# A change to a kernel

A Trainium2 kernel in raw Bass. Each change is traced through the code before it is run; then its result is given, and at the end why.

## The inputs

From the reference program:

~~~python
kernel_name = 'mk_dlrm_tower_d1_rec_r8_bd5c98'
~~~

The reference program's inputs, by name, type and shape:

~~~text
dense_ctx: float32 [2048, 16]
ids: int32 [2048, 26]
tbl_0: float32 [125000, 32]
tbl_1: float32 [1250, 32]
tbl_2: float32 [125000, 32]
tbl_3: float32 [12500, 32]
tbl_4: float32 [1250, 32]
tbl_5: float32 [125000, 32]
tbl_6: float32 [12500, 32]
tbl_7: float32 [12500, 32]
tbl_8: float32 [12500, 32]
tbl_9: float32 [1000, 32]
tbl_10: float32 [12500, 32]
tbl_11: float32 [1250, 32]
tbl_12: float32 [1000, 32]
tbl_13: float32 [12500, 32]
tbl_14: float32 [1250, 32]
tbl_15: float32 [125000, 32]
tbl_16: float32 [1000, 32]
tbl_17: float32 [1000, 32]
tbl_18: float32 [1250, 32]
tbl_19: float32 [1250, 32]
tbl_20: float32 [125000, 32]
tbl_21: float32 [1250, 32]
tbl_22: float32 [1250, 32]
tbl_23: float32 [1000, 32]
tbl_24: float32 [125000, 32]
tbl_25: float32 [1250, 32]
W_top1: float32 [272, 512]
b_top1: float32 [512]
W_top2: float32 [512, 256]
b_top2: float32 [256]
W_top3: float32 [256, 1]
L0_rec_W1: float32 [128, 26, 26]
L0_rec_b1: float32 [128]
L0_rec_W2: float32 [128, 128, 26]
L0_rec_b2: float32 [128]
~~~

## The kernel

This version passes the check below. Lines that stand in the diff are not repeated here, as marked.

~~~python
import concourse.bass as bass
from concourse import mybir
from contextlib import ExitStack
F32 = mybir.dt.float32
ALU = mybir.AluOpType
ACT = mybir.ActivationFunctionType
P = 128
# ... lines 8 to 14 stand in the diff
STEPS = P // G
HALF = STEPS // 2
BANK_STEPS = 4
BANKS_PER_HALF = HALF // BANK_STEPS
BANKS_PER_TILE = 2 * BANKS_PER_HALF
NA, NB_, NC = 9, 9, 8
A0, B0, C0 = 0, 9, 18
OFF_AB = [2 * sum(NA - x for x in range(d)) for d in range(NA)]
WITHIN_AB = NA * (NA + 1)
OFF_C = [WITHIN_AB + sum(NC - x for x in range(d)) for d in range(NC)]
WITHIN = WITHIN_AB + NC * (NC + 1) // 2
CROSS = NA * NB_
SECOND = CROSS + FIELDS
COLS = WITHIN + SECOND
ONE = FIELDS
FIELDS1 = FIELDS + 1
SECOND_FROM = 3
SECOND_FIELDS = FIELDS1 - SECOND_FROM
KEPT = NC + 1
ROW_B = NA * FIELDS
WID_B = FIELDS - B0
# ... lines 36 to 43 stand in the diff
        def sb(name, shape, dt=F32):
            return ctx.enter_context(nc.sbuf_tensor(name, shape, dt))
        def sem(name):
            return ctx.enter_context(nc.semaphore(name))
        ids_all = sb("ids_all", [P, TILES, FIELDS], mybir.dt.int32)
        ids_now = sb("ids_now", [P, TILES_PER_BLOCK, FIELDS], mybir.dt.int32)
        rows = [sb(f"rows{i}", [P, FIELDS * EMB]) for i in range(2)]
        raw = sb("raw", [P, STEPS, FIELDS])
        pairs = [sb(f"pairs{i}", [P, HALF, COLS]) for i in range(2)]
        diag = [sb(f"diag{i}", [P, HALF, FIELDS1, G]) for i in range(2)]
# ... lines 54 to 61 stand in the diff
        top2 = sb("top2", [P, TOP1 // P, TOP2])
        top3 = sb("top3", [P, TOP2 // P])
        bias = sb("bias", [P, 2])
# ... lines 65 to 89 stand in the diff
        w2_loaded = sem("w2_loaded")
        dense_loaded = sem("dense_loaded")
        small_loaded = sem("small_loaded")
        identity_ready = sem("identity_ready")
        identity_ones = sem("identity_ones")
        consts_ready = sem("consts_ready")
        pair_w_ready = sem("pair_w_ready")
        pair_w_raw = sem("pair_w_raw")
        ring_filled = sem("ring_filled")
        ring_emptied = sem("ring_emptied")
        wide_step = sem("wide_step")
        wide_ready = sem("wide_ready")
        gathered = [sem(f"gathered{i}") for i in range(2)]
        tiles_begun = sem("tiles_begun")
        rows_free = sem("rows_free")
        raw_ready = sem("raw_ready")
# ... lines 106 to 111 stand in the diff
        mlp_copied = sem("mlp_copied")
        y_stored = sem("y_stored")
        w2_jobs = [range(j, min(j + 4, FIELDS)) for j in range(0, FIELDS, 4)]
        dense_jobs = [range(t, t + 4) for t in range(0, TILES, 4)]
# ... lines 116 to 127 stand in the diff
            by_lane = ids.rearrange("(n t g) f -> g t n f", g=G, t=STEPS)
# ... lines 129 to 135 stand in the diff
            for dst, src in (
                (bias[:, 0:1], b1.rearrange("(p o) -> p o", o=1)),
                (bias[:, 1:2], b2.rearrange("(p o) -> p o", o=1)),
                (bias_top1[:, :], b_top1.rearrange("(m p) -> p m", p=P)),
                (bias_top2[:, :], b_top2.rearrange("(m p) -> p m", p=P)),
                (top3[:, :], w_top3.rearrange("(m p) o -> p (m o)", p=P)),
                (top1[:, :, :], w_top1[0:H1 + H2, :].rearrange("(m p) n -> p m n", p=P)),
                (top1_dense[:, :], w_top1[H1 + H2:H1 + H2 + DENSE, :]),
# ... lines 144 to 151 stand in the diff
            nc.gpsimd.memset(identity[:, :], 1.0).then_inc(identity_ones, 1)
            pool.wait_ge(identity_ones, 1)
            nc.gpsimd.affine_select(out=identity[:, :], in_=identity[:, :], compare_op=ALU.is_equal,
# ... lines 155 to 163 stand in the diff
                    pool.sem_inc(tiles_begun, 1)
                    for f in range(FIELDS):
                        nc.gpsimd.indirect_dma_start(
# ... lines 167 to 175 stand in the diff
            dve.wait_ge(consts_ready, 3)
            for h in range(2):
# ... lines 178 to 185 stand in the diff
                    pair_w[:, at:at + n * wid].rearrange("p (l m) -> p l m", m=wid),
                    lm[:, l0:l0 + n, m0:FIELDS], ml[:, l0:l0 + n, m0:FIELDS], ALU.add).then_inc(pair_w_raw, 1)
            dve.wait_ge(pair_w_raw, 3)
            for l0, n, wid, at in ((A0, NA, FIELDS, 0), (B0, NB_, WID_B, ROW_B), (C0, NC, NC, ROW_C)):
                first = l0 * (FIELDS + 1)
                nc.vector.tensor_copy(pair_w[:, at:at + (wid + 1) * (n - 1) + 1:wid + 1],
                                      w1_rows[:, first:first + (FIELDS + 1) * (n - 1) + 1:FIELDS + 1]
                                      ).then_inc(pair_w_ready, 1)
            dve.wait_ge(pair_w_ready, 3)
            nc.vector.tensor_copy(sums[:, ONE, :], pair_w[:, :]).then_inc(wide_step, 1)
            steps = [1]
            def settle():
                dve.wait_ge(wide_step, steps[0])
# ... lines 199 to 293 stand in the diff
                    pe.wait_ge(ring_emptied, n - len(ring) + 1)
                return ring[n % len(ring)]
            pe.wait_ge(w2_loaded, 16)
            for n, job in enumerate(w2_jobs):
                bank = take_bank(n)
                for x, j in enumerate(job):
                    ins = nc.tensor.transpose(bank[:, P * x:P * (x + 1)], w2_rows[:, :, j], identity[:, :])
                ins.then_inc(ring_filled, 1)
            pe.wait_ge(pair_w_ready, 3)
            for j in range(FIELDS):
                bank = take_bank(SUMS_FROM + j)
# ... lines 305 to 391 stand in the diff
            for n, job in enumerate(w2_jobs):
                bank = filled(n)
                nc.scalar.copy(w2_t[:, job[0]:job[-1] + 1, :],
                               bank[:, 0:P * len(job)].rearrange("p (j h) -> p j h", h=P)).then_inc(ring_emptied, 1)
# ... lines 396 to 420 stand in the diff
                        acc_first[n % 2][0:WITHIN, 0:BANK_STEPS * FIELDS1 * G].rearrange(
                            "p (t j g) -> p t j g", j=FIELDS1, g=G)).then_inc(triples_copied, 1)
                    nc.scalar.copy(
                        trip2[0:SECOND, :, tokens].rearrange("p j (t g) -> p t j g", g=G),
# ... lines 425 to 446 stand in the diff
    import numpy as _np
    import concourse.bacc as _bacc
    from concourse import mybir as _mybir
    from concourse.bass_utils import run_bass_kernel_spmd as _run
    nc = _bacc.Bacc("TRN2", target_bir_lowering=False, num_devices=1)
    arrays, args = {}, []
    for name in _INS:
        a = _np.ascontiguousarray(inputs[name])
        arrays[f"in_{name}"] = a
        args.append(nc.dram_tensor(f"in_{name}", a.shape, _mybir.dt.from_np(a.dtype), kind="ExternalInput").ap())
    y = nc.dram_tensor("out_y", (TOKENS, 1), _mybir.dt.float32, kind="ExternalOutput").ap()
    build(nc, args[0], args[1], args[2:2 + FIELDS], *args[2 + FIELDS:], y)
    r = _run(nc, [arrays], core_ids=[0])
    return r.results[0]["out_y"]
~~~

## The check

Each version is built for the chip and then run in the instruction-level simulator with its race detector on. The run must end, and the outputs must be finite and agree with the reference within bounds. A version can fail by a data race, a semaphore race, a deadlock, NaN or inf, wrong values, a read of memory that it has not written, or a refusal by the build. The simulator fills memory that was never written with NaN and refuses most reads of bytes that still belong to an earlier tile.

## Change 1, to the kernel above

~~~diff
--- before.py
+++ after.py
@@ -8,7 +8,7 @@
 TOKENS, FIELDS, EMB, DENSE = 2048, 26, 32, 16
 H1, H2, TOP1, TOP2 = 128, 128, 512, 256
 TILES = TOKENS // P
-TILES_PER_BLOCK = 4
+TILES_PER_BLOCK = 2
 BLOCKS = TILES // TILES_PER_BLOCK
 BLOCK = TILES_PER_BLOCK * P
 G = P // EMB
@@ -36,8 +36,12 @@
 ROW_C = ROW_B + NB_ * WID_B
 PAIRS = ROW_C + NC * NC
 W = PAIRS + 1
-ONE2, ONE1, FIRST1 = NC, NC + 1, NC + 2
-SLOTS = NC + 2 + NC
+MIXED = NA + NB_
+GRAM_FIELDS = NC - 1
+GRAM = GRAM_FIELDS * MIXED
+ALL2 = SECOND + MIXED
+ONE2, ONE1, SLOT_GRAM = NC, NC + 1, NC + 2
+SLOTS = NC + 3
 def build(nc, dense_ctx, ids, tables, w_top1, b_top1, w_top2, b_top2, w_top3, w1, b1, w2, b2, out):
     ctx = ExitStack()
     with ctx:
@@ -54,8 +58,10 @@
         trip1 = sb("trip1", [P, FIELDS1, BLOCK])
         trip2 = sb("trip2", [P, KEPT, BLOCK])
         weights1 = sb("weights1", [P, FIELDS1, P])
+        gram = sb("gram", [P, BLOCK])
         weights2 = sb("weights2", [P, SLOTS, P])
         pair_w = sb("pair_w", [P, W])
+        w1_rows = sb("w1_rows", [P, FIELDS * FIELDS])
         identity = sb("identity", [P, P])
         top1 = sb("top1", [P, 2, TOP1])
         top1_dense = sb("top1_dense", [DENSE, TOP1])
@@ -65,25 +71,24 @@
         bias_top1 = sb("bias_top1", [P, TOP1 // P])
         bias_top2 = sb("bias_top2", [P, TOP2 // P])
         dense_rows = sb("dense_rows", [P, TILES, DENSE])
-        dense_t = sb("dense_t", [DENSE, TOKENS])
-        y_all = sb("y_all", [1, TOKENS])
-        late = sb("late", [P, 8 * BLOCK])
+        late = sb("late", [P, max(FIELDS1 * WITHIN, 8 * BLOCK)])
         z = late[:, 0:2 * BLOCK].rearrange("p (m n) -> p m n", n=BLOCK)
         hid1 = late[:, 2 * BLOCK:6 * BLOCK].rearrange("p (m n) -> p m n", n=BLOCK)
         hid2 = late[:, 6 * BLOCK:8 * BLOCK].rearrange("p (m n) -> p m n", n=BLOCK)
         wide1 = late[:, 0:FIELDS1 * WITHIN].rearrange("p (j c) -> p j c", c=WITHIN)
-        wide2 = sb("wide2", [P, SLOTS, SECOND])
-        w2_rows = trip2[:, :, :].rearrange("p j n -> p (j n)")[:, 0:H1 * FIELDS].rearrange(
+        wide2 = sb("wide2", [P, SLOTS, GRAM])
+        w2_rows = pairs[1][:, :, :].rearrange("p t c -> p (t c)")[:, 0:H1 * FIELDS].rearrange(
             "p (i j) -> p i j", j=FIELDS)
         w2_t = weights1[:, 0:FIELDS, :]
-        w1_rows = trip2[:, :, :].rearrange("p j n -> p (j n)")[:, H1 * FIELDS:H1 * FIELDS + FIELDS * FIELDS]
-        sums_flat = trip1[:, :, :].rearrange("p j n -> p (j n)")[:, 0:FIELDS1 * W]
-        sums = sums_flat.rearrange("p (j c) -> p j c", c=W)
+        sums_flat = sb("sums", [P, FIELDS1 * W])
+        sums = sums_flat[:, :].rearrange("p (j c) -> p j c", c=W)
+        y_all = sums_flat[0:1, 0:TOKENS]
+        dense_t = sums_flat[0:DENSE, TOKENS:2 * TOKENS]
         acc_first = [ctx.enter_context(nc.psum_tensor(f"acc_first{i}", [P, 512], F32)) for i in range(2)]
         acc_second = [ctx.enter_context(nc.psum_tensor(f"acc_second{i}", [P, 512], F32)) for i in range(2)]
         acc_z = [ctx.enter_context(nc.psum_tensor(f"acc_z{i}", [P, 512], F32)) for i in range(2)]
         acc_mlp = [ctx.enter_context(nc.psum_tensor(f"acc_mlp{i}", [P, 512], F32)) for i in range(2)]
-        ring = acc_first + acc_second
+        ring = acc_z + acc_mlp
         ids_loaded = sem("ids_loaded")
         ids_copied = sem("ids_copied")
         w1_loaded = sem("w1_loaded")
@@ -106,6 +111,7 @@
         half_ready = sem("half_ready")
         triples_done = sem("triples_done")
         triples_copied = sem("triples_copied")
+        gram_ready = sem("gram_ready")
         z_done = sem("z_done")
         z_copied = sem("z_copied")
         mlp_done = sem("mlp_done")
@@ -116,12 +122,15 @@
         wide1_jobs = [range(j, min(j + 4, FIELDS1)) for j in range(0, FIELDS1, 4)]
         wide2_jobs = [range(j, min(j + 4, SLOTS)) for j in range(0, SLOTS, 4)]
         SUMS_FROM = len(w2_jobs)
-        DENSE_FROM = SUMS_FROM + FIELDS
-        WIDE1_FROM = DENSE_FROM + len(dense_jobs)
+        WIDE1_FROM = SUMS_FROM + FIELDS
         WIDE2_FROM = WIDE1_FROM + len(wide1_jobs)
-        JOBS = WIDE2_FROM + len(wide2_jobs)
+        DENSE_FROM = WIDE2_FROM + len(wide2_jobs)
+        JOBS = DENSE_FROM + len(dense_jobs)
         MLP_BANKS = TOP1 // P + TOP2 // P + 1
         HALF_STEPS = G + 1 + NA + NC + 1
+        def wait_for(eng, semaphore, value):
+            if not isinstance(value, int) or value > 0:
+                eng.wait_ge(semaphore, value)
         block = ctx.enter_context(nc.Block())
         @block.sync
         def _(sp):
@@ -129,7 +138,7 @@
             for g in range(G):
                 sp.dma_start(ids_all[EMB * g:EMB * (g + 1), :, :], by_lane[g]).then_inc(ids_loaded, 16)
             sp.dma_start(w2_rows, w2).then_inc(w2_loaded, 16)
-            sp.dma_start(w1_rows, w1.rearrange("i l m -> i (l m)")).then_inc(w1_loaded, 16)
+            sp.dma_start(w1_rows[:, :], w1.rearrange("i l m -> i (l m)")).then_inc(w1_loaded, 16)
             sp.dma_start(pair_w[:, PAIRS:W], b1.rearrange("(p o) -> p o", o=1)).then_inc(w1_loaded, 16)
             sp.dma_start(dense_rows[:, :, :], dense_ctx.rearrange("(n p) d -> p n d", p=P)).then_inc(
                 dense_loaded, 16)
@@ -144,8 +153,15 @@
                 (top2[:, :, :], w_top2.rearrange("(m p) n -> p m n", p=P)),
             ):
                 sp.dma_start(dst, src, allow_slow_non_contiguous=True).then_inc(small_loaded, 16)
+            for i in range(BLOCKS):
+                sp.wait_ge(triples_copied, (i + 1) * 2 * BANKS_PER_TILE * TILES_PER_BLOCK)
+                for c in range(GRAM_FIELDS):
+                    sp.dma_start(gram[MIXED * c:MIXED * (c + 1), :],
+                                 trip2[CROSS:CROSS + MIXED, c, :]).then_inc(gram_ready, 16)
+                sp.dma_start(trip2[SECOND:ALL2, NC, :],
+                             trip2[CROSS:CROSS + MIXED, NC - 1, :]).then_inc(gram_ready, 16)
             sp.wait_ge(mlp_copied, MLP_BANKS * BLOCKS)
-            sp.dma_start(out.rearrange("n o -> o n"), y_all[:, :]).then_inc(y_stored, 16)
+            sp.dma_start(out.rearrange("n o -> o n"), y_all).then_inc(y_stored, 16)
             sp.wait_ge(y_stored, 16)
         @block.gpsimd
         def _(pool):
@@ -155,9 +171,9 @@
                                     fill=0.0, base=0, pattern=[[-1, P]],
                                     channel_multiplier=1).then_inc(identity_ready, 1)
             pool.wait_ge(ids_loaded, 16 * G)
-            with pool.Fori(0, BLOCKS) as i:
+            def gather_block(i):
                 for q in range(TILES_PER_BLOCK):
-                    pool.wait_ge(rows_free, i * TILES_PER_BLOCK + (q + 1))
+                    wait_for(pool, rows_free, i * TILES_PER_BLOCK + (q - 1))
                     nc.gpsimd.tensor_copy(ids_now[:, q, :], ids_all[:, i * TILES_PER_BLOCK + q, :]).then_inc(
                         ids_copied, 1)
                     pool.wait_ge(ids_copied, i * TILES_PER_BLOCK + (q + 1))
@@ -167,9 +183,11 @@
                             out=rows[q % 2][:, EMB * f:EMB * (f + 1)], out_offset=None, in_=tables[f],
                             in_offset=bass.IndirectOffsetOnAxis(ids_now[:, q, f:f + 1], 0),
                         ).then_inc(gathered[q % 2], 16)
+            gather_block(0)
+            with pool.Fori(1, BLOCKS) as i:
+                gather_block(i)
         @block.vector
         def _(dve):
-            dve.sem_inc(rows_free, 2)
             for h in range(2):
                 nc.vector.memset(diag[h][:, :, :, :], 0.0).then_inc(consts_ready, 1)
             nc.vector.memset(wide2[:, :, :], 0.0).then_inc(consts_ready, 1)
@@ -178,8 +196,8 @@
                 for g in range(G):
                     nc.vector.memset(diag[h][EMB * g:EMB * (g + 1), :, ONE, g], 1.0).then_inc(consts_ready, 1)
             dve.wait_ge(w1_loaded, 32)
-            lm = w1_rows.rearrange("p (l m) -> p l m", m=FIELDS)
-            ml = w1_rows.rearrange("p (m l) -> p l m", l=FIELDS)
+            lm = w1_rows[:, :].rearrange("p (l m) -> p l m", m=FIELDS)
+            ml = w1_rows[:, :].rearrange("p (m l) -> p l m", l=FIELDS)
             for l0, n, wid, at in ((A0, NA, FIELDS, 0), (B0, NB_, WID_B, ROW_B), (C0, NC, NC, ROW_C)):
                 m0 = FIELDS - wid
                 nc.vector.tensor_tensor(
@@ -199,95 +217,105 @@
             def step(ins):
                 steps[0] += 1
                 ins.then_inc(wide_step, 1)
-            dve.wait_ge(ring_emptied, DENSE_FROM)
-            settle()
-            def strided(first, stride, n, lo, num, by):
-                v = sums_flat[:, first:first + stride * n].rearrange("p (l x) -> p x l", x=stride)
-                return v[:, lo:lo + by * (num - 1) + 1:by, :]
-            groups = (
-                (A0, NA, 0, FIELDS, [(B0, NB_ + NC, 0, FIELDS, B0, 1)]),
-                (B0, NB_, ROW_B, WID_B, [(A0, NA, B0, 1, 0, FIELDS), (C0, NC, ROW_B, WID_B, NB_, 1)]),
-                (C0, NC, ROW_C, NC, [(A0, NA, C0, 1, 0, FIELDS), (B0, NB_, ROW_B + NB_, 1, 0, WID_B)]),
-            )
-            for l0, n, row, wid, _others in groups:
-                for d in range(n):
-                    at = (OFF_AB[d] + (n - d) * (l0 == B0)) if l0 != C0 else OFF_C[d]
-                    first = row + d
-                    step(nc.vector.tensor_copy(
-                        wide1[:, :, at:at + n - d],
-                        sums[:, :, first:first + (wid + 1) * (n - d - 1) + 1:wid + 1]))
-            settle()
-            for second in (False, True):
-                for l0, n, _row, _wid, others in groups:
-                    for c0, num, base, per_l, lo, by in others:
-                        for d in range(n - second):
-                            e = d + second
-                            at = (OFF_AB[e] + (n - e) * (l0 == B0)) if l0 != C0 else OFF_C[e]
-                            first = (l0 * W + per_l * e if second else (l0 + e) * W) + base
-                            dst = wide1[:, c0:c0 + num, at:at + n - e]
-                            step(nc.vector.tensor_tensor(
-                                dst, dst, strided(first, W + per_l, n - e, lo, num, by), ALU.add))
+            def make_weights():
+                dve.wait_ge(ring_emptied, WIDE1_FROM)
                 settle()
-            by_c = wide2[:, 0:NC, 0:CROSS].rearrange("p c (a b) -> p c a b", b=NB_)
-            rows_a = sums[:, :, 0:ROW_B].rearrange("p j (l m) -> p j l m", m=FIELDS)
-            rows_b = sums[:, :, ROW_B:ROW_C].rearrange("p j (l m) -> p j l m", m=WID_B)
-            for c in range(NC):
-                step(nc.vector.tensor_tensor(
-                    by_c[:, c], rows_a[:, C0 + c, :, B0:C0],
-                    rows_a[:, B0:C0, :, C0 + c].rearrange("p b a -> p a b"), ALU.add))
-            step(nc.vector.tensor_copy(wide2[:, ONE2, CROSS:SECOND], sums[:, 0:FIELDS, PAIRS]))
-            w_a = pair_w[:, 0:ROW_B].rearrange("p (l m) -> p l m", m=FIELDS)
-            w_b = pair_w[:, ROW_B:ROW_C].rearrange("p (l m) -> p l m", m=WID_B)
-            step(nc.vector.tensor_copy(wide2[:, ONE1, 0:CROSS].rearrange("p (a b) -> p a b", b=NB_),
-                                       w_a[:, :, B0:C0]))
-            step(nc.vector.tensor_copy(wide2[:, FIRST1:SLOTS, CROSS:CROSS + NA],
-                                       w_a[:, :, C0:FIELDS].rearrange("p l c -> p c l")))
-            step(nc.vector.tensor_copy(wide2[:, FIRST1:SLOTS, CROSS + NA:CROSS + NA + NB_],
-                                       w_b[:, :, NB_:WID_B].rearrange("p l c -> p c l")))
-            settle()
-            for c in range(NC):
-                step(nc.vector.tensor_tensor(
-                    by_c[:, c], by_c[:, c], rows_b[:, 0:NA, :, NB_ + c], ALU.add))
-            settle()
-            dve.wait_ge(small_loaded, 16 * 8)
-            nc.vector.tensor_scalar(bias[:, :], bias[:, :], float(EMB), None, ALU.mult).then_inc(wide_ready, 1)
+                def strided(first, stride, n, lo, num, by):
+                    v = sums_flat[:, first:first + stride * n].rearrange("p (l x) -> p x l", x=stride)
+                    return v[:, lo:lo + by * (num - 1) + 1:by, :]
+                groups = (
+                    (A0, NA, 0, FIELDS, [(B0, NB_ + NC, 0, FIELDS, B0, 1)]),
+                    (B0, NB_, ROW_B, WID_B, [(A0, NA, B0, 1, 0, FIELDS), (C0, NC, ROW_B, WID_B, NB_, 1)]),
+                    (C0, NC, ROW_C, NC, [(A0, NA, C0, 1, 0, FIELDS), (B0, NB_, ROW_B + NB_, 1, 0, WID_B)]),
+                )
+                for l0, n, row, wid, _others in groups:
+                    for d in range(n):
+                        at = (OFF_AB[d] + (n - d) * (l0 == B0)) if l0 != C0 else OFF_C[d]
+                        first = row + d
+                        step(nc.vector.tensor_copy(
+                            wide1[:, :, at:at + n - d],
+                            sums[:, :, first:first + (wid + 1) * (n - d - 1) + 1:wid + 1]))
+                settle()
+                for second in (False, True):
+                    for l0, n, _row, _wid, others in groups:
+                        for c0, num, base, per_l, lo, by in others:
+                            for d in range(n - second):
+                                e = d + second
+                                at = (OFF_AB[e] + (n - e) * (l0 == B0)) if l0 != C0 else OFF_C[e]
+                                first = (l0 * W + per_l * e if second else (l0 + e) * W) + base
+                                dst = wide1[:, c0:c0 + num, at:at + n - e]
+                                step(nc.vector.tensor_tensor(
+                                    dst, dst, strided(first, W + per_l, n - e, lo, num, by), ALU.add))
+                    settle()
+                by_c = wide2[:, 0:NC, 0:CROSS].rearrange("p c (a b) -> p c a b", b=NB_)
+                rows_a = sums[:, :, 0:ROW_B].rearrange("p j (l m) -> p j l m", m=FIELDS)
+                rows_b = sums[:, :, ROW_B:ROW_C].rearrange("p j (l m) -> p j l m", m=WID_B)
+                for c in range(NC):
+                    step(nc.vector.tensor_tensor(
+                        by_c[:, c], rows_a[:, C0 + c, :, B0:C0],
+                        rows_a[:, B0:C0, :, C0 + c].rearrange("p b a -> p a b"), ALU.add))
+                step(nc.vector.tensor_copy(wide2[:, ONE2, CROSS:SECOND], sums[:, 0:FIELDS, PAIRS]))
+                w_a = pair_w[:, 0:ROW_B].rearrange("p (l m) -> p l m", m=FIELDS)
+                w_b = pair_w[:, ROW_B:ROW_C].rearrange("p (l m) -> p l m", m=WID_B)
+                step(nc.vector.tensor_copy(wide2[:, ONE1, 0:CROSS].rearrange("p (a b) -> p a b", b=NB_),
+                                           w_a[:, :, B0:C0]))
+                for c0, num, dst in (
+                    (0, GRAM_FIELDS, wide2[:, SLOT_GRAM, 0:GRAM].rearrange("p (c l) -> p c l", l=MIXED)),
+                    (GRAM_FIELDS, 1, wide2[:, ONE1, SECOND:ALL2].rearrange("p (c l) -> p c l", l=MIXED)),
+                ):
+                    step(nc.vector.tensor_copy(dst[:, :, 0:NA],
+                                               w_a[:, :, C0 + c0:C0 + c0 + num].rearrange("p l c -> p c l")))
+                    step(nc.vector.tensor_copy(dst[:, :, NA:MIXED],
+                                               w_b[:, :, NB_ + c0:NB_ + c0 + num].rearrange("p l c -> p c l")))
+                settle()
+                for c in range(NC):
+                    step(nc.vector.tensor_tensor(
+                        by_c[:, c], by_c[:, c], rows_b[:, 0:NA, :, NB_ + c], ALU.add))
+                settle()
+                dve.wait_ge(small_loaded, 16 * 8)
+                nc.vector.tensor_scalar(bias[:, :], bias[:, :], float(EMB), None, ALU.mult).then_inc(wide_ready, 1)
+            def product_tile(i, q):
+                dve.wait_ge(gathered[q % 2], i * (16 * FIELDS * TILES_PER_BLOCK // 2)
+                            + 16 * FIELDS * (q // 2 + 1))
+                wait_for(dve, half_ready, i * (2 * TILES_PER_BLOCK * HALF_STEPS) + 2 * q * HALF_STEPS)
+                nc.vector.transpose(raw[:, :, :].rearrange("p t f -> p f t"),
+                                    rows[q % 2][:, :].rearrange("p (f t) -> p f t", t=EMB)
+                                    ).then_inc(raw_ready, 1)
+                dve.wait_ge(raw_ready, i * TILES_PER_BLOCK + (q + 1))
+                dve.sem_inc(rows_free, 1)
+                for h in range(2):
+                    x = raw[:, HALF * h:HALF * (h + 1), :]
+                    ab = x[:, :, A0:C0].rearrange("p t (s l) -> p t s l", s=2)
+                    dst = pairs[h]
+                    wait_for(dve, triples_done, i * (BANKS_PER_TILE * TILES_PER_BLOCK)
+                                + BANKS_PER_HALF * (2 * q + h + 1))
+                    for g in range(G):
+                        lanes = slice(EMB * g, EMB * (g + 1))
+                        nc.vector.tensor_copy(diag[h][lanes, :, 0:FIELDS, g], x[lanes]).then_inc(half_ready, 1)
+                    nc.vector.tensor_copy(dst[:, :, WITHIN + CROSS:COLS], x).then_inc(half_ready, 1)
+                    for d in range(NA):
+                        nc.vector.tensor_tensor(
+                            dst[:, :, OFF_AB[d]:OFF_AB[d] + 2 * (NA - d)].rearrange("p t (s l) -> p t s l", s=2),
+                            ab[:, :, :, 0:NA - d], ab[:, :, :, d:NA], ALU.mult).then_inc(half_ready, 1)
+                    for d in range(NC):
+                        nc.vector.tensor_tensor(
+                            dst[:, :, OFF_C[d]:OFF_C[d] + NC - d],
+                            x[:, :, C0:FIELDS - d], x[:, :, C0 + d:FIELDS], ALU.mult).then_inc(half_ready, 1)
+                    nc.vector.tensor_tensor(
+                        dst[:, :, WITHIN:WITHIN + CROSS].rearrange("p t (a b) -> p t a b", b=NB_),
+                        x[:, :, A0:B0].unsqueeze(3).broadcast_to([P, HALF, NA, NB_]),
+                        x[:, :, B0:C0].unsqueeze(2).broadcast_to([P, HALF, NA, NB_]),
+                        ALU.mult).then_inc(half_ready, 1)
             dve.wait_ge(consts_ready, 3 + 2 * G)
-            with dve.Fori(0, BLOCKS) as i:
+            dve.wait_ge(ring_filled, len(w2_jobs))
+            product_tile(0, 0)
+            make_weights()
+            product_tile(0, 1)
+            with dve.Fori(1, BLOCKS) as i:
                 for q in range(TILES_PER_BLOCK):
-                    dve.wait_ge(gathered[q % 2], i * (16 * FIELDS * TILES_PER_BLOCK // 2)
-                                + 16 * FIELDS * (q // 2 + 1))
-                    dve.wait_ge(half_ready, i * (2 * TILES_PER_BLOCK * HALF_STEPS) + 2 * q * HALF_STEPS)
-                    nc.vector.transpose(raw[:, :, :].rearrange("p t f -> p f t"),
-                                        rows[q % 2][:, :].rearrange("p (f t) -> p f t", t=EMB)
-                                        ).then_inc(raw_ready, 1)
-                    dve.wait_ge(raw_ready, i * TILES_PER_BLOCK + (q + 1))
-                    dve.sem_inc(rows_free, 1)
-                    for h in range(2):
-                        x = raw[:, HALF * h:HALF * (h + 1), :]
-                        ab = x[:, :, A0:C0].rearrange("p t (s l) -> p t s l", s=2)
-                        dst = pairs[h]
-                        dve.wait_ge(triples_done, i * (BANKS_PER_TILE * TILES_PER_BLOCK)
-                                    + BANKS_PER_HALF * (2 * q + h + 1))
-                        for g in range(G):
-                            lanes = slice(EMB * g, EMB * (g + 1))
-                            nc.vector.tensor_copy(diag[h][lanes, :, 0:FIELDS, g], x[lanes]).then_inc(half_ready, 1)
-                        nc.vector.tensor_copy(dst[:, :, WITHIN + CROSS:COLS], x).then_inc(half_ready, 1)
-                        for d in range(NA):
-                            nc.vector.tensor_tensor(
-                                dst[:, :, OFF_AB[d]:OFF_AB[d] + 2 * (NA - d)].rearrange("p t (s l) -> p t s l", s=2),
-                                ab[:, :, :, 0:NA - d], ab[:, :, :, d:NA], ALU.mult).then_inc(half_ready, 1)
-                        for d in range(NC):
-                            nc.vector.tensor_tensor(
-                                dst[:, :, OFF_C[d]:OFF_C[d] + NC - d],
-                                x[:, :, C0:FIELDS - d], x[:, :, C0 + d:FIELDS], ALU.mult).then_inc(half_ready, 1)
-                        nc.vector.tensor_tensor(
-                            dst[:, :, WITHIN:WITHIN + CROSS].rearrange("p t (a b) -> p t a b", b=NB_),
-                            x[:, :, A0:B0].unsqueeze(3).broadcast_to([P, HALF, NA, NB_]),
-                            x[:, :, B0:C0].unsqueeze(2).broadcast_to([P, HALF, NA, NB_]),
-                            ALU.mult).then_inc(half_ready, 1)
+                    product_tile(i, q)
         @block.tensor
         def _(pe):
-            pe.sem_inc(triples_done, 2 * BANKS_PER_HALF)
             pe.wait_ge(identity_ready, 1)
             def take_bank(n):
                 if n >= len(ring):
@@ -305,87 +333,94 @@
                 pe.wait_ge(ring_emptied, j // 4 + 1)
                 nc.tensor.matmul(bank[:, 0:W], w2_t[:, j, :], pair_w[:, :], start=True, stop=True).then_inc(
                     ring_filled, 1)
-            pe.wait_ge(dense_loaded, 16)
-            for n, job in enumerate(dense_jobs):
-                bank = take_bank(DENSE_FROM + n)
-                for x, t in enumerate(job):
-                    ins = nc.tensor.transpose(bank[0:DENSE, P * x:P * (x + 1)], dense_rows[:, t, :], identity[:, :])
-                ins.then_inc(ring_filled, 1)
-            pe.wait_ge(wide_ready, 1)
-            for n, job in enumerate(wide1_jobs):
-                bank = take_bank(WIDE1_FROM + n)
-                for x, j in enumerate(job):
-                    ins = nc.tensor.transpose(bank[0:WITHIN, P * x:P * (x + 1)], wide1[:, j, :], identity[:, :])
-                ins.then_inc(ring_filled, 1)
-            for n, job in enumerate(wide2_jobs):
-                bank = take_bank(WIDE2_FROM + n)
-                for x, j in enumerate(job):
-                    ins = nc.tensor.transpose(bank[0:SECOND, P * x:P * (x + 1)], wide2[:, j, :], identity[:, :])
-                ins.then_inc(ring_filled, 1)
-            pe.wait_ge(ring_emptied, JOBS)
-            pe.wait_ge(small_loaded, 16 * 8)
-            with pe.Fori(0, BLOCKS) as i:
-                for q in range(TILES_PER_BLOCK):
-                    for h in range(2):
-                        pe.wait_ge(half_ready, i * (2 * TILES_PER_BLOCK * HALF_STEPS)
-                                   + HALF_STEPS * (2 * q + h + 1))
-                        for s in range(BANKS_PER_HALF):
-                            n = BANKS_PER_TILE * q + BANKS_PER_HALF * h + s
-                            pe.wait_ge(triples_copied, i * (2 * BANKS_PER_TILE * TILES_PER_BLOCK) + 2 * (n + 1))
-                            for x in range(BANK_STEPS):
-                                t = BANK_STEPS * s + x
-                                nc.tensor.matmul(
-                                    acc_first[n % 2][0:WITHIN, FIELDS1 * G * x:FIELDS1 * G * (x + 1)],
-                                    pairs[h][:, t, 0:WITHIN],
-                                    diag[h][:, t, :, :].rearrange("p j g -> p (j g)"), start=True, stop=True)
-                                ins = nc.tensor.matmul(
-                                    acc_second[n % 2][0:SECOND, SECOND_FIELDS * G * x:SECOND_FIELDS * G * (x + 1)],
-                                    pairs[h][:, t, WITHIN:COLS],
-                                    diag[h][:, t, SECOND_FROM:FIELDS1, :].rearrange("p j g -> p (j g)"),
-                                    start=True, stop=True)
-                            ins.then_inc(triples_done, 1)
-                pe.wait_ge(triples_copied, (i + 1) * (2 * BANKS_PER_TILE * TILES_PER_BLOCK) + 4)
-                nc.tensor.matmul(acc_z[0][:, :], weights1[0:WITHIN, ONE, :], trip1[0:WITHIN, ONE, :],
-                                 start=True, stop=False)
-                nc.tensor.matmul(acc_z[0][:, :], weights2[0:SECOND, ONE1, :], trip2[0:SECOND, NC, :],
-                                 start=False, stop=False)
-                for c in range(NC):
-                    ins = nc.tensor.matmul(acc_z[0][:, :], weights2[0:SECOND, FIRST1 + c, :],
-                                           trip2[0:SECOND, c, :], start=False, stop=(c == NC - 1))
-                ins.then_inc(z_done, 1)
+            def weights_and_dense():
+                pe.wait_ge(wide_ready, 1)
+                for n, job in enumerate(wide1_jobs):
+                    bank = take_bank(WIDE1_FROM + n)
+                    for x, j in enumerate(job):
+                        ins = nc.tensor.transpose(bank[0:WITHIN, P * x:P * (x + 1)], wide1[:, j, :], identity[:, :])
+                    ins.then_inc(ring_filled, 1)
+                for n, job in enumerate(wide2_jobs):
+                    bank = take_bank(WIDE2_FROM + n)
+                    for x, j in enumerate(job):
+                        ins = nc.tensor.transpose(bank[0:GRAM, P * x:P * (x + 1)], wide2[:, j, :], identity[:, :])
+                    ins.then_inc(ring_filled, 1)
+                pe.wait_ge(dense_loaded, 16)
+                for n, job in enumerate(dense_jobs):
+                    bank = take_bank(DENSE_FROM + n)
+                    for x, t in enumerate(job):
+                        ins = nc.tensor.transpose(bank[0:DENSE, P * x:P * (x + 1)], dense_rows[:, t, :], identity[:, :])
+                    ins.then_inc(ring_filled, 1)
+                pe.wait_ge(ring_emptied, JOBS)
+                pe.wait_ge(small_loaded, 16 * 8)
+            def triple_tile(i, q):
+                for h in range(2):
+                    pe.wait_ge(half_ready, i * (2 * TILES_PER_BLOCK * HALF_STEPS)
+                               + HALF_STEPS * (2 * q + h + 1))
+                    for s in range(BANKS_PER_HALF):
+                        n = BANKS_PER_TILE * q + BANKS_PER_HALF * h + s
+                        wait_for(pe, triples_copied, i * (2 * BANKS_PER_TILE * TILES_PER_BLOCK) + 2 * (n - 1))
+                        for x in range(BANK_STEPS):
+                            t = BANK_STEPS * s + x
+                            nc.tensor.matmul(
+                                acc_first[n % 2][0:WITHIN, FIELDS1 * G * x:FIELDS1 * G * (x + 1)],
+                                pairs[h][:, t, 0:WITHIN],
+                                diag[h][:, t, :, :].rearrange("p j g -> p (j g)"), start=True, stop=True)
+                            ins = nc.tensor.matmul(
+                                acc_second[n % 2][0:SECOND, SECOND_FIELDS * G * x:SECOND_FIELDS * G * (x + 1)],
+                                pairs[h][:, t, WITHIN:COLS],
+                                diag[h][:, t, SECOND_FROM:FIELDS1, :].rearrange("p j g -> p (j g)"),
+                                start=True, stop=True)
+                        ins.then_inc(triples_done, 1)
+            def contract(i):
+                pe.wait_ge(triples_copied, (i + 1) * (2 * BANKS_PER_TILE * TILES_PER_BLOCK))
                 for j in range(FIELDS):
-                    nc.tensor.matmul(acc_z[1][:, :], weights1[0:WITHIN, j, :], trip1[0:WITHIN, j, :],
+                    nc.tensor.matmul(acc_z[1][:, 0:BLOCK], weights1[0:WITHIN, j, :], trip1[0:WITHIN, j, :],
                                      start=(j == 0), stop=False)
                 for c in range(NC):
-                    nc.tensor.matmul(acc_z[1][:, :], weights2[0:CROSS, c, :], trip2[0:CROSS, c, :],
+                    nc.tensor.matmul(acc_z[1][:, 0:BLOCK], weights2[0:CROSS, c, :], trip2[0:CROSS, c, :],
                                      start=False, stop=False)
-                nc.tensor.matmul(acc_z[1][:, :], weights2[0:SECOND, ONE2, :], trip2[0:SECOND, NC, :],
+                nc.tensor.matmul(acc_z[1][:, 0:BLOCK], weights2[0:SECOND, ONE2, :], trip2[0:SECOND, NC, :],
+                                 start=False, stop=True).then_inc(z_done, 1)
+                pe.wait_ge(gram_ready, (i + 1) * (16 * NC))
+                nc.tensor.matmul(acc_z[0][:, 0:BLOCK], weights1[0:WITHIN, ONE, :], trip1[0:WITHIN, ONE, :],
+                                 start=True, stop=False)
+                nc.tensor.matmul(acc_z[0][:, 0:BLOCK], weights2[0:GRAM, SLOT_GRAM, :], gram[0:GRAM, :],
+                                 start=False, stop=False)
+                nc.tensor.matmul(acc_z[0][:, 0:BLOCK], weights2[0:ALL2, ONE1, :], trip2[0:ALL2, NC, :],
                                  start=False, stop=True).then_inc(z_done, 1)
                 base = i * MLP_BANKS
                 pe.wait_ge(z_copied, i * 2 + 2)
                 for m in range(TOP1 // P):
-                    pe.wait_ge(mlp_copied, base + max(m - 1, 0))
+                    wait_for(pe, mlp_copied, base + max(m - 1, 0))
                     cols = slice(P * m, P * (m + 1))
-                    nc.tensor.matmul(acc_mlp[m % 2][:, :], top1[:, 0, cols], z[:, 0, :], start=True, stop=False)
-                    nc.tensor.matmul(acc_mlp[m % 2][:, :], top1[:, 1, cols], z[:, 1, :], start=False, stop=False)
-                    nc.tensor.matmul(acc_mlp[m % 2][:, :], top1_dense[:, cols],
+                    nc.tensor.matmul(acc_mlp[m % 2][:, 0:BLOCK], top1[:, 0, cols], z[:, 0, :], start=True, stop=False)
+                    nc.tensor.matmul(acc_mlp[m % 2][:, 0:BLOCK], top1[:, 1, cols], z[:, 1, :], start=False, stop=False)
+                    nc.tensor.matmul(acc_mlp[m % 2][:, 0:BLOCK], top1_dense[:, cols],
                                      dense_t[:, bass.ds(i * BLOCK, BLOCK)],
                                      start=False, stop=True).then_inc(mlp_done, 1)
                 for m in range(TOP2 // P):
                     pe.wait_ge(mlp_copied, base + TOP1 // P)
                     for k in range(TOP1 // P):
-                        ins = nc.tensor.matmul(acc_mlp[m % 2][:, :], top2[:, k, P * m:P * (m + 1)], hid1[:, k, :],
+                        ins = nc.tensor.matmul(acc_mlp[m % 2][:, 0:BLOCK], top2[:, k, P * m:P * (m + 1)], hid1[:, k, :],
                                                start=(k == 0), stop=(k == TOP1 // P - 1))
                     ins.then_inc(mlp_done, 1)
                 pe.wait_ge(mlp_copied, base + (MLP_BANKS - 1))
                 for k in range(TOP2 // P):
-                    ins = nc.tensor.matmul(acc_mlp[0][0:1, :], top3[:, k:k + 1], hid2[:, k, :],
+                    ins = nc.tensor.matmul(acc_mlp[0][0:1, 0:BLOCK], top3[:, k:k + 1], hid2[:, k, :],
                                            start=(k == 0), stop=(k == TOP2 // P - 1))
                 ins.then_inc(mlp_done, 1)
                 pe.wait_ge(mlp_copied, base + MLP_BANKS)
+            triple_tile(0, 0)
+            triple_tile(0, 1)
+            weights_and_dense()
+            contract(0)
+            with pe.Fori(1, BLOCKS) as i:
+                for q in range(TILES_PER_BLOCK):
+                    triple_tile(i, q)
+                contract(i)
         @block.scalar
         def _(act):
-            act.sem_inc(triples_copied, 4)
             def filled(n):
                 act.wait_ge(ring_filled, n + 1)
                 return ring[n % len(ring)]
@@ -396,25 +431,26 @@
             for j in range(FIELDS):
                 bank = filled(SUMS_FROM + j)
                 nc.scalar.copy(sums[:, j, :], bank[:, 0:W]).then_inc(ring_emptied, 1)
-            for n in range(len(dense_jobs)):
-                bank = filled(DENSE_FROM + n)
-                nc.scalar.copy(dense_t[:, BLOCK * n:BLOCK * (n + 1)], bank[0:DENSE, :]).then_inc(ring_emptied, 1)
-            for n, job in enumerate(wide1_jobs):
-                bank = filled(WIDE1_FROM + n)
-                nc.scalar.copy(weights1[0:WITHIN, job[0]:job[-1] + 1, :],
-                               bank[0:WITHIN, 0:P * len(job)].rearrange("p (j h) -> p j h", h=P)
-                               ).then_inc(ring_emptied, 1)
-            for n, job in enumerate(wide2_jobs):
-                bank = filled(WIDE2_FROM + n)
-                nc.scalar.copy(weights2[0:SECOND, job[0]:job[-1] + 1, :],
-                               bank[0:SECOND, 0:P * len(job)].rearrange("p (j h) -> p j h", h=P)
-                               ).then_inc(ring_emptied, 1)
-            act.wait_ge(small_loaded, 16 * 8)
-            with act.Fori(0, BLOCKS) as i:
-                act.wait_ge(z_done, i * 2)
+            def weights_and_dense():
+                for n, job in enumerate(wide1_jobs):
+                    bank = filled(WIDE1_FROM + n)
+                    nc.scalar.copy(weights1[0:WITHIN, job[0]:job[-1] + 1, :],
+                                   bank[0:WITHIN, 0:P * len(job)].rearrange("p (j h) -> p j h", h=P)
+                                   ).then_inc(ring_emptied, 1)
+                for n, job in enumerate(wide2_jobs):
+                    bank = filled(WIDE2_FROM + n)
+                    nc.scalar.copy(weights2[0:GRAM, job[0]:job[-1] + 1, :],
+                                   bank[0:GRAM, 0:P * len(job)].rearrange("p (j h) -> p j h", h=P)
+                                   ).then_inc(ring_emptied, 1)
+                for n in range(len(dense_jobs)):
+                    bank = filled(DENSE_FROM + n)
+                    nc.scalar.copy(dense_t[:, 4 * P * n:4 * P * (n + 1)], bank[0:DENSE, :]).then_inc(ring_emptied, 1)
+                act.wait_ge(small_loaded, 16 * 8)
+            def copy_triples(i):
+                wait_for(act, z_done, i * 2)
                 for n in range(BANKS_PER_TILE * TILES_PER_BLOCK):
                     act.wait_ge(triples_done, i * (BANKS_PER_TILE * TILES_PER_BLOCK)
-                                + (2 * BANKS_PER_HALF + n + 1))
+                                + (n + 1))
                     tokens = slice(BANK_STEPS * G * n, BANK_STEPS * G * (n + 1))
                     nc.scalar.copy(
                         trip1[0:WITHIN, :, tokens].rearrange("p j (t g) -> p t j g", g=G),
@@ -425,22 +461,29 @@
                         acc_second[n % 2][0:SECOND, 0:BANK_STEPS * SECOND_FIELDS * G].rearrange(
                             "p (t j g) -> p t j g", j=SECOND_FIELDS, g=G)[:, :, SECOND_FIELDS - KEPT:SECOND_FIELDS, :]
                     ).then_inc(triples_copied, 1)
-                for m in range(2):
-                    act.wait_ge(z_done, i * 2 + (m + 1))
-                    nc.scalar.activation(z[:, m, :], acc_z[m][:, :], ACT.Identity,
+            def copy_results(i):
+                for n, m in enumerate((1, 0)):
+                    act.wait_ge(z_done, i * 2 + (n + 1))
+                    nc.scalar.activation(z[:, m, :], acc_z[m][:, 0:BLOCK], ACT.Identity,
                                          bias=bias[:, m:m + 1]).then_inc(z_copied, 1)
                 for m in range(MLP_BANKS):
                     act.wait_ge(mlp_done, i * MLP_BANKS + (m + 1))
                     if m < TOP1 // P:
-                        ins = nc.scalar.activation(hid1[:, m, :], acc_mlp[m % 2][:, :], ACT.Relu,
+                        ins = nc.scalar.activation(hid1[:, m, :], acc_mlp[m % 2][:, 0:BLOCK], ACT.Relu,
                                                    bias=bias_top1[:, m:m + 1])
                     elif m < MLP_BANKS - 1:
                         k = m - TOP1 // P
-                        ins = nc.scalar.activation(hid2[:, k, :], acc_mlp[k % 2][:, :], ACT.Relu,
+                        ins = nc.scalar.activation(hid2[:, k, :], acc_mlp[k % 2][:, 0:BLOCK], ACT.Relu,
                                                    bias=bias_top2[:, k:k + 1])
                     else:
-                        ins = nc.scalar.copy(y_all[:, bass.ds(i * BLOCK, BLOCK)], acc_mlp[0][0:1, :])
+                        ins = nc.scalar.copy(y_all[:, bass.ds(i * BLOCK, BLOCK)], acc_mlp[0][0:1, 0:BLOCK])
                     ins.then_inc(mlp_copied, 1)
+            copy_triples(0)
+            weights_and_dense()
+            copy_results(0)
+            with act.Fori(1, BLOCKS) as i:
+                copy_triples(i)
+                copy_results(i)
 _INS = (["dense_ctx", "ids"] + [f"tbl_{f}" for f in range(FIELDS)]
         + ["W_top1", "b_top1", "W_top2", "b_top2", "W_top3", "L0_rec_W1", "L0_rec_b1", "L0_rec_W2", "L0_rec_b2"])
 def kernel(**inputs):
~~~

### Trace

Step 1. The hunks in order.
- Constants: `TILES_PER_BLOCK` 4→2, so BLOCKS = 8 and BLOCK = 256.
- New constants: MIXED = 18, GRAM_FIELDS = 7, GRAM = 126, ALL2 = 125; SLOTS goes from 18 to 11.
- SBUF: new `gram`, `w1_rows` and `sums` tensors. `w2_rows` moves to `pairs[1]`. `y_all` and `dense_t` become views of `sums_flat`. `late` and `wide2` are resized.
- PSUM: the ring becomes `acc_z + acc_mlp`. Semaphore `gram_ready` is new.
- Job order: dense jobs go last. Helper `wait_for` is new.
- SP: DMAs fill `gram` and `trip2[SECOND:ALL2, NC, :]`.
- Pool: block 0 is peeled, and the `rows_free` target goes from q+1 to q-1.
- DVE: `sem_inc(rows_free, 2)` is removed, and `make_weights` and `product_tile` are introduced.
- PE: `sem_inc(triples_done, 2 * BANKS_PER_HALF)` is removed, the `triples_copied` target goes from 2(n+1) to 2(n-1), and the contraction is reordered.
- ACT: `sem_inc(triples_copied, 4)` is removed, the `triples_done` target goes from 8+n+1 to n+1, and block 0 is peeled.

Step 2. Does SBUF still hold everything? In bytes per partition:
- ids_all 1664, ids_now 208, rows 6656, raw 3328, pairs 29824, diag 13824;
- trip1 27648, trip2 9216, weights1 13824, gram 1024, weights2 5632, pair_w 1808;
- w1_rows 2704, identity 512, top1 4096, top1_dense 2048, top2 4096, small biases and top3 40;
- dense_rows 1024, late 13608, wide2 5544, sums 48816.
The sum is 197144. The Trainium skill's SBUF page gives about 208 KiB (212992) usable, so about 15 KiB is spare.

Step 3. Do the aliased views fit and stay ordered? `w2_rows` needs 128·26 = 3328 elements and `pairs[1]` has 16·233 = 3728. DVE writes `pairs` only after `dve.wait_ge(ring_filled, len(w2_jobs))`, that is 7, which the PE's last w2 transpose reaches. `dense_t` ends at element 4096 of 12204. ACT writes it after ring fills that the PE issues behind `pe.wait_ge(wide_ready, 1)`, and DVE raises `wide_ready` after its last `settle()` over the reads of `sums`. Both aliases are ordered.

Step 4. Ring numbers: the w2 jobs are 0..6 and the sums jobs 7..32, so WIDE1_FROM = 33. WIDE2_FROM = 40, DENSE_FROM = 43 and JOBS = 47. `make_weights` waits for `ring_emptied` 33, which ACT reaches with its 26 copies into `sums`, before `copy_triples(0)`. That wait can be met without any triples. The ring banks are disjoint from `acc_first`/`acc_second`, so triples issued in between do not touch ring contents.

Step 5. The credit removals, one semaphore at a time. Before, `rows_free` began at 2 and tile q waited for q+1. Now it begins at 0 and waits for q-1: tile 0 gives -1 and tile 1 gives 0, both skipped by `value > 0`. Tile 2 (i=1, q=0) waits for 1, which is raised after tile 0's transpose. The shift of 2 matches the removed 2.

Step 6. `triples_copied` began at 4. PE waited for 2(n+1) and now waits for 2(n-1): n=0 gives -2, n=1 gives 0, n=2 gives 2, n=15 gives 28. The block end went from 32(i+1)+4 to 32(i+1). The shift of 4 matches the removed 4. SP's new wait of (i+1)·2·8·2 = 32(i+1) uses the same base.

Step 7. `triples_done` began at 2·4 = 8. ACT's wait went from 8+n+1 to n+1, consistent with a base of 0. The other waiter is DVE, in `product_tile`:
`wait_for(dve, triples_done, i * (BANKS_PER_TILE * TILES_PER_BLOCK) + BANKS_PER_HALF * (2 * q + h + 1))`.
The old line read `BANKS_PER_HALF * (2 * q + h + 1)` as well. With the old credit of 8, the first halves asked for 4 and 8 and passed at once, and the third asked for 12, meaning 4 real banks. With a base of 0 the same target asks for 4 real banks before the first half is produced. Is the shift made elsewhere? `wait_for` only drops values of 0 or less, and 4 is above 0.

Step 8. Can `triples_done` reach 4 on its own? Its printed increment is `ins.then_inc(triples_done, 1)` in `triple_tile`. The first one comes behind `pe.wait_ge(half_ready, ... HALF_STEPS * (2 * q + h + 1))` = 23 for i=q=h=0, with HALF_STEPS = 4+1+9+8+1 = 23. The printed increments of `half_ready` are the copies and multiplies in `product_tile`, all of which follow the DVE wait for 4. Half 0 therefore has `half_ready` = 0, PE waits for 23 and DVE waits for 4. Could another PE line raise it? None does, and the old ACT target of 8+n+1 for bank n accounts for the removed credit of 8 plus one per bank, leaving no room for another source.

Step 9. Do the other engines stop too? ACT reaches `copy_triples(0)`: z_done 0 is skipped, and it waits for `triples_done` 1, which never comes. SP waits for `triples_copied` 32. Pool gathers tiles 0 and 1, then waits for `rows_free`. Tile 0's transpose raises that to 1, so Pool also begins tile 2's gather into `rows[0]`, which is free by then, and next waits for 2. Every engine is then stopped, whatever the schedule.

Step 10. The remaining places. The `gram` DMAs read trip2 partitions 81..98, which are fields 0..17. 7·18 = 126 rows are filled and the eighth group goes to 107..124. ACT's next block waits for `z_done` 2i, and the second `z_done` of a block follows `gram_ready` (i+1)·128, so the transfers have landed before trip2 is rewritten. The full total is awaited, so sharing one semaphore among 8 DMAs is safe. The weights match: `w_a[..., C0 + c]` and `w_b[..., NB_ + c]` go to rows 18c+l. Columns 81..106 of slot ONE1 stay zero from the memset. No fault here.

Step 11. Could anything be met before the stall? The startup transposes, sums and gathers up to that point are ordered by steps 3 to 5. Expressions such as `i * 2 + (-1)` in a loop register depend on the builder, and no printed line shows them refused. The certain fault is the unshifted DVE target on `triples_done` with its credit of 8 gone. The forecast is that DVE and PE wait on each other in the first half of tile 0 and the run does not end.

Verdict before the run: it deadlocks (chance of passing: 3 in 100).

### Result

The version deadlocked.

~~~text
DeadlockException: Deadlock detected!
simulate(): machine quiescent with 64 timeline(s) still parked — deadlock:
  core 0 I-1021: parked on SemWait { wait: SyncWait { sync_type: semaphore, id: 120, ant_name: Some("half_ready"), wait_mode: sem_ge_imm, wait_value: Some(23), wait_reg: None }, receive_overhead_ns: 29 }
  core 0 I-1674: parked on SemWait { wait: SyncWait { sync_type: semaphore, id: 121, ant_name: Some("triples_done"), wait_mode: sem_ge_imm, wait_value: Some(1), wait_reg: None }, receive_overhead_ns: 8 }
[cut]
~~~

## Trying a fix

Steps 7 and 8 found this fault. PE's wait for `half_ready` 23 and ACT's for `triples_done` 1 are their stalls; DVE's wait for 4 is not shown before the cut. Its target needs the removed credit of 8 subtracted, giving `2 * q + h - 1`.

~~~diff
--- before.py
+++ after.py
@@ -289,5 +289,5 @@
                     dst = pairs[h]
                     wait_for(dve, triples_done, i * (BANKS_PER_TILE * TILES_PER_BLOCK)
-                                + BANKS_PER_HALF * (2 * q + h + 1))
+                                + BANKS_PER_HALF * (2 * q + h - 1))
                     for g in range(G):
                         lanes = slice(EMB * g, EMB * (g + 1))
~~~

Block 0 now has targets -4, 0, 4 and 8: `wait_for` skips two, and each later half waits until the previous contents of `pairs[h]` and `diag[h]` were consumed. In loop blocks the smallest target is 12. No space changes. The risk lies in what the stall hid: looped expressions with negative terms, the new `gram` transfers and the alias of `w2_rows`. Their ordering and arithmetic recount cleanly, so a pass is likely. Chance of passing: 87 in 100.

The patched version passed the check.

The pass confirms that the shifted target ends the stall and that all 8 blocks then agree with the reference; the patched version was not run on a chip. It cures the fault: the reuse guard on `pairs[h]` and `diag[h]` stays, with no added order and no part of the change given up. The other printed waits of the removed credits were already shifted. The `gram` transfers and aliases passed only together with the rest, so no hunk is proven alone.

## Why change 1 failed

The rule is that a cycle of semaphore waits, each standing ahead of the increment that another needs, never ends. It comes from the code. The Trainium skill's page on debugging hangs lists unsatisfiable waits as a cause, so a chip would hang too (not run).

Before the change, `pe.sem_inc(triples_done, 2 * BANKS_PER_HALF)` protected these lines: its credit let DVE fill both buffers before PE had finished any bank.

The trace in hindsight. The forecast of the trace was right. Steps 7 and 8 decided it, and both hold. Step 9's ACT wait is printed in the message.

Step 6 gives the old block-end target with the new `TILES_PER_BLOCK`. With 4 tiles it was 64(i+1)+4, so the target changed by more than the shift of 4; the credit's part of it is still 4.

Step 8 rested partly on inferring from ACT's shift that no other increment exists; ACT's stall supports that. Step 11's doubt about negative offsets with a loop register is settled for the build by the patched version, which passes with `i * TILES_PER_BLOCK + (q - 1)` kept and one more such target added. It also keeps the aliases, the `gram` transfers and the SBUF total of 197144 bytes from steps 2, 3 and 10.

To carry over. When an initial semaphore credit is removed, list every wait on that semaphore on every engine and check that each target drops by the credit or can still be reached without it. Then run the first trip from zero.
